# A change to a kernel

A Trainium2 kernel in Tile for eight cores. Each change is traced through the code before it is run; then its result is given, and at the end why.

## The inputs

From the reference program:

~~~python
kernel_name = 'mk_xattn_seq_d2_seqx_r8_9d7c83'
~~~

The reference program's inputs, by name, type and shape, before any split over the cores:

~~~text
x: bfloat16 [32, 64, 128]
ctx_768: bfloat16 [32, 64, 96]
L0_xattn_Wq1: bfloat16 [128, 1024]
L0_xattn_Wk1: bfloat16 [128, 1024]
L0_xattn_Wv1: bfloat16 [128, 1024]
L0_xattn_Wo1: bfloat16 [1024, 128]
L0_xattn_bo1: bfloat16 [128]
L0_xattn_Wq2: bfloat16 [128, 1024]
L0_xattn_Wk2: bfloat16 [96, 1024]
L0_xattn_Wv2: bfloat16 [96, 1024]
L0_xattn_Wo2: bfloat16 [1024, 128]
L0_xattn_bo2: bfloat16 [128]
L0_xattn_Wp: bfloat16 [128, 1024]
L0_xattn_bp: bfloat16 [1024]
L0_xattn_Wf: bfloat16 [512, 128]
L0_xattn_bf: bfloat16 [128]
L0_xattn_g1: bfloat16 [128]
L0_xattn_b1: bfloat16 [128]
L0_xattn_g2: bfloat16 [128]
L0_xattn_b2: bfloat16 [128]
L0_xattn_g3: bfloat16 [128]
L0_xattn_b3: bfloat16 [128]
L1_xattn_Wq: bfloat16 [128, 128]
L1_xattn_bq: bfloat16 [128]
L1_xattn_Wk: bfloat16 [96, 128]
L1_xattn_bk: bfloat16 [128]
L1_xattn_Wv: bfloat16 [96, 128]
L1_xattn_bv: bfloat16 [128]
L1_xattn_Wo: bfloat16 [128, 128]
L1_xattn_bo: bfloat16 [128]
L1_xattn_ln_g: bfloat16 [128]
L1_xattn_ln_b: bfloat16 [128]
L1_xattn_W1: bfloat16 [128, 512]
L1_xattn_b1: bfloat16 [512]
L1_xattn_W2: bfloat16 [512, 128]
L1_xattn_b2: bfloat16 [128]
~~~

## The kernel

This version passes the check below.

~~~python
import concourse.bass as bass
from concourse import mybir
BF = mybir.dt.bfloat16
F32 = mybir.dt.float32
ALU = mybir.AluOpType
ACT = mybir.ActivationFunctionType
AX = mybir.AxisListType
PSUM = bass.MemoryType.PSUM
CORES = ("core_a", "core_b", "hbm")
EPS = 1e-5
def input_shard_spec():
    return {"x": (CORES, None, None), "ctx_768": (CORES, None, None)}
ORDER = """
warm:P 0.0.L1:D 1.0.L1:D 0.0.L2:A 1.0.L2:A 0.0.L3:D prm1:P warm1:P eprm1:D 0.0.TR:P warm1:P 1.0.L3:D 0.0.H:D
1.0.TR:P 0.1.K0:P 1.0.H:A 0.1.Q0:P 0.1.eK0:A 0.1.Q1:P 0.1.eQ0:D 0.1.K1:P 0.1.eQ1:A 1.1.K1:P 1.1.Q0:P 0.1.eK1:D
1.1.eK1:A 1.1.V1:P 0.1.V0:P 1.1.eQ0:D 1.1.eV1:A 1.1.K0:P 0.1.S:P 0.1.eV0:A 1.1.eK0:D 0.1.T:P ctx:P 0.1.M0:D
1.1.Q1:P ectx:A 0.1.V1:P 1.1.eQ1:A 0.1.M1:D k1:P 0.2.K0:P 0.1.eV1:D 0.1.B0:P 0.2.eK0:A 0.1.B1:P ek1:D 1.1.S:P
0.1.X0:A 0.2.V0:P 0.1.X1:A 1.1.M1:D 0.1.U0:P 1.2.K0:P 0.2.eV0:A 0.2.K1:P 1.1.M0:D 0.1.U1:P 0.1.O:P 1.2.eK0:A
0.1.C:D 0.1.Wb:P 0.2.eK1:A 0.1.eO1:D 1.1.T:P 0.1.eO0:A 0.1.R1:P 0.1.R0:P 0.1.N1:D 1.1.B0:P 1.1.B1:P 0.1.N0:D
1.1.X0:A prm2:P 1.2.K1:P eprm2:D 1.1.X1:A 0.1.W0:P pb:D 1.2.eK1:D 1.1.U0:P 0.1.W1:P 1.1.U1:P 1.1.V0:P 0.1.La:D
bw1:P 1.1.C:D 1.1.eV0:A 0.1.L1:D 0.1.xb:D 1.1.R0:P sW1:D 0.1.L2:A ys:D 1.1.O:P ebw1:A 1.1.R1:P 0.1.L3:D
1.1.eO1:D 1.1.eO0:A bq:P 0.1.TR:P 1.2.V0:P 0.1.H:A ebq:D 0.2.V1:P 1.1.N1:D 1.2.V1:P 1.2.eV0:A 1.1.Wb:P 1.1.N0:D
0.2.Q1:P 0.2.eV1:A 0.2.Q0:P 0.2.eQ1:D 1.1.W0:P 0.2.eQ0:A WT:P 1.1.W1:P 1.2.eV1:A 0.2.S:P 1.1.La:D eWT:A 0.2.T:P
1.1.L1:D 0.2.M0:D 1.1.L2:A WW:P 0.2.M1:D 1.1.xb:A v1:P eWW:A 0.2.B0:P 1.1.L3:D ev1:D 0.2.B1:P 0.2.X0:A 1.1.TR:P
1.1.H:D 0.2.X1:A 0.2.U0:P 1.2.Q0:P 1.2.Q1:P 1.2.eQ0:D 0.2.O:P 1.2.eQ1:A 0.2.U1:P 0.2.eO1:D 0.2.Wb:P 0.2.eO0:A
1.2.S:P 0.2.C:D 1.2.T:P 1.2.M0:D 0.2.R0:P 0.2.R1:P 1.2.M1:D 1.2.B0:P 0.2.N0:D 1.2.X0:A 1.2.B1:P 0.2.N1:D
1.2.X1:A 1.2.U0:P 0.2.W0:P 0.2.W1:P PG1:A 1.2.U1:P 1.2.O:P 0.2.La:D 1.2.C:D 0.2.L1:D 0.2.xb:D 0.2.L2:G
0.3.GAb:P 1.2.eO1:D 1.2.eO0:A 1.2.R1:P 1.2.R0:P 0.2.L3:D 1.2.N1:D 0.3.AAb:P 1.2.N0:D 0.2.TR:P 1.2.Wb:P 0.2.H:A
1.2.W0:P 1.2.W1:P 0.3.GA:P 1.2.La:D 0.3.AA:P 0.3.G0:A 0.3.XT:P 1.2.L1:D 1.2.xb:D 0.3.G1:A 1.3.GAb:P 1.2.L2:G
0.3.eXT:D 0.3.Y0:D 1.3.XT:P 1.3.AAb:P 1.3.eXT:D 0.3.Xb:P 1.2.L3:D 0.3.X0_:P 0.3.Y1:D 1.2.TR:P 1.2.H:D 0.3.X1_:P
1.3.GA:P 0.3.eQ:A 1.3.AA:P 1.3.G0:A 0.3.T0:P 1.3.G1:A 0.3.T1:P 1.3.Y0:D 1.3.Xb:P 0.3.S1:P PE1:A 1.3.Y1:D
0.3.S0:P 0.3.M1:D 1.3.X0_:P 1.3.X1_:P 0.3.M0:D 1.3.eQ:A 0.3.B1:P 1.3.S0:P 0.3.X1:A 0.3.B0:P 1.3.M0:D 1.3.S1:P
0.3.X0:A 1.3.T0:P 1.3.M1:D 1.3.T1:P 1.3.B0:P 0.3.O0:P 1.3.X0:A 1.3.B1:P 0.3.O1:P 1.3.X1:A 1.3.O0:P wh1:P
0.3.rc:D 0.3.on:D PG2:A 1.3.O1:P 0.3.TO:P wh3:P 1.3.rc:D 0.3.eT:D 1.3.on:D 0.3.OP:P 1.3.TO:P wh3:P 0.3.La:D
1.3.eT:A 0.3.L1:D 0.3.xb:A 1.3.OP:P 0.3.L2:G 0.3.HPb0:P 0.3.LA:D 0.3.HPb1:P 1.3.La:D 0.3.TA:P wh1:P 1.3.L1:D
1.3.xb:A 0.3.eTA:D 1.3.HPb0:P 1.3.L2:G 1.3.LA:D 0.3.RT:P 1.3.HPb1:P 0.3.H:D 1.3.TA:P 1.3.eTA:A 1.3.RT:P
0.3.HP0:P 0.3.HP1:P 1.3.H:D 0.3.PR:P 0.3.J0:A 0.3.J1:A 1.3.HP1:P 0.3.Y20:P 1.3.HP0:P 1.3.J1:A 0.3.Y21:P
1.3.PR:P 1.3.J0:A 0.3.ey:D 1.3.Y20:P 1.3.Y21:P 1.3.ey:A
"""
def kernel(tc, ins, outs):
    nc = tc.nc
    out = outs[0][:, :, :].rearrange("b s d -> (b s) d")
    I = ins
    x_in = I["x"][:, :, :].rearrange("b s d -> (b s) d").rearrange("(t p) d -> p t d", p=128)
    c_in = I["ctx_768"][:, :, :].rearrange("b s d -> (b s) d").rearrange("(t p) d -> p t d", p=128)
    PE, AC, DV = mybir.EngineType.PE, mybir.EngineType.Activation, mybir.EngineType.DVE
    with (
        tc.tile_pool(name="w", bufs=1) as wp,
        tc.tile_pool(name="a", bufs=1) as ap,
        tc.tile_pool(name="t", bufs=2) as tp,
        tc.tile_pool(name="ps", bufs=6, space=PSUM) as pb,
        tc.tile_pool(name="pss", bufs=2, space=PSUM) as psm,
        tc.manual_schedule(engines={PE, AC, DV}),
    ):
        p1r = wp.tile([2, 128], BF, name="p1r")
        for i, key in enumerate(("g1", "b1")):
            nc.scalar.dma_start(out=p1r[i : i + 1, :], in_=I["L0_xattn_" + key][:].unsqueeze(0))
        nc.scalar.preload_act_table_set("natural_log_exp_and_others")
        def load(shape, src, nm, eng=nc.sync):
            t = wp.tile(shape, BF, name=nm)
            eng.dma_start(out=t[:], in_=src)
            return t
        def w2(key, r, c, nm):
            return load([r, c], I[key][:, :], nm)
        def wch(key, n, nm):
            return load([128, n, 128], I[key][:, :].rearrange("(c p) d -> p c d", p=128), nm)
        def row(t, r, off, key):
            n = I[key].shape[0]
            nc.sync.dma_start(out=t[r : r + 1, off : off + n], in_=I[key][:].unsqueeze(0))
        ident = wp.tile([128, 128], BF, name="ident")
        wz = wp.tile([128, 512], BF, name="wz")
        nc.vector.memset(wz[:], 0.0)
        p2r = wp.tile([8, 128], BF, name="p2r")
        br = wp.tile([128, 2176], BF, name="br")
        nc.vector.memset(br[:], 0.0)
        BO = {}
        off = 0
        for key, n in (("L0_xattn_bo1", 128), ("L0_xattn_bo2", 128), ("L0_xattn_bp", 1024), ("L0_xattn_bf", 128), ("L1_xattn_bo", 128), ("L1_xattn_b1", 512), ("L1_xattn_b2", 128)):
            BO[key] = off
            off += n
        def brow(key):
            row(br, 0, BO[key], key)
        xs0 = load([128, 2, 128], x_in, "x0")
        nc.gpsimd.memset(ident[:], 0.0)
        nc.gpsimd.affine_select(out=ident[:], in_=ident[:], compare_op=ALU.not_equal, fill=1.0, base=0, pattern=[[-1, 128]], channel_multiplier=1)
        Wq1 = w2("L0_xattn_Wq1", 128, 1024, "Wq1")
        Wk1 = w2("L0_xattn_Wk1", 128, 1024, "Wk1")
        ctx = load([128, 2, 96], c_in, "ctx")
        Wk2 = w2("L0_xattn_Wk2", 96, 1024, "Wk2")
        Wv1 = w2("L0_xattn_Wv1", 128, 1024, "Wv1")
        Wv2 = w2("L0_xattn_Wv2", 96, 1024, "Wv2")
        Wk = wp.tile([97, 128], BF, name="Wk")
        nc.sync.dma_start(out=Wk[0:96, :], in_=I["L1_xattn_Wk"][:, :])
        row(Wk, 96, 0, "L1_xattn_bk")
        Wo1 = wch("L0_xattn_Wo1", 8, "Wo1")
        Wv = wp.tile([97, 128], BF, name="Wv")
        nc.sync.dma_start(out=Wv[0:96, :], in_=I["L1_xattn_Wv"][:, :])
        row(Wv, 96, 0, "L1_xattn_bv")
        nc.gpsimd.dma_start(out=br[0:1, BO["L0_xattn_bo1"] : BO["L0_xattn_bo1"] + 128], in_=I["L0_xattn_bo1"][:].unsqueeze(0))
        for i, key in enumerate(("L0_xattn_g2", "L0_xattn_b2", "L0_xattn_g3", "L0_xattn_b3", "L1_xattn_ln_g", "L1_xattn_ln_b", "L1_xattn_bq", "L0_xattn_bf")):
            nc.gpsimd.dma_start(out=p2r[i : i + 1, :], in_=I[key][:].unsqueeze(0))
        Wq2 = w2("L0_xattn_Wq2", 128, 1024, "Wq2")
        Wo2 = wch("L0_xattn_Wo2", 8, "Wo2")
        brow("L0_xattn_bo2")
        Wp = w2("L0_xattn_Wp", 128, 1024, "Wp")
        brow("L0_xattn_bp")
        Wf = wch("L0_xattn_Wf", 4, "Wf")
        brow("L0_xattn_bf")
        Wq = w2("L1_xattn_Wq", 128, 128, "Wq")
        Wo = w2("L1_xattn_Wo", 128, 128, "Wo")
        brow("L1_xattn_bo")
        W1 = w2("L1_xattn_W1", 128, 512, "W1")
        brow("L1_xattn_b1")
        W2 = wch("L1_xattn_W2", 4, "W2")
        brow("L1_xattn_b2")
        epst = wp.tile([128, 1], F32, name="epst")
        nc.vector.memset(epst[:], EPS)
        ind = wp.tile([128, 2], BF, name="ind")
        nc.vector.memset(ind[:], 0.0)
        nc.vector.memset(ind[0:64, 0:1], 1.0)
        nc.vector.memset(ind[64:128, 1:2], 1.0)
        e0 = wp.tile([128, 128], BF, name="e0")
        nc.vector.memset(e0[:], 0.0)
        nc.vector.memset(e0[0:1, :], 1.0)
        ctxT = ap.tile([97, 256], BF, name="ctxT")
        nc.vector.memset(ctxT[96:97, :], 1.0)
        kmask = wp.tile([128, 16], F32, name="kmask")
        nc.gpsimd.memset(kmask[:], 1.0)
        nc.gpsimd.affine_select(out=kmask[:], in_=kmask[:], compare_op=ALU.is_ge, fill=0.0, base=0, pattern=[[-8, 16]], channel_multiplier=1)
        nc.gpsimd.affine_select(out=kmask[:], in_=kmask[:], compare_op=ALU.is_ge, fill=0.0, base=7, pattern=[[8, 16]], channel_multiplier=-1)
        v1 = ap.tile([128, 4, 8, 2, 9], BF, name="v1")
        nc.gpsimd.memset(v1[:], 0.0)
        nc.gpsimd.memset(v1[0:64, :, :, 0, 8:9], 1.0)
        nc.gpsimd.memset(v1[64:128, :, :, 1, 8:9], 1.0)
        def big(nm, dt=F32):
            return pb.tile([128, 512], dt, name=nm, tag="b")
        def small(nm, shape, dt=F32):
            return psm.tile(shape, dt, name=nm, tag="s")
        mm = nc.tensor.matmul
        def scopy(o, i):
            nc.scalar.copy(o, i)
        def vcopy(o, i):
            nc.vector.tensor_copy(o, i)
        prm = wp.tile([128, 10], F32, name="prm")
        G1, B1, G2, B2, G3, B3, G4, B4, BQ = [prm[:, i : i + 1] for i in range(9)]
        BFF = prm[:, 9:10]
        RS = "3"
        X = {}
        STEP = {}
        cp = {"A": scopy, "D": vcopy}
        def step(name):
            def reg(f):
                STEP[name] = f
                return f
            return reg
        def tmp(nm, shape, dt=BF):
            X["count"] = X.get("count", 0) + 1
            return ap.tile(shape, dt, name=f"{nm}_{X['count']}")
        def par_rows(par):
            return slice(64 * par, 64 * par + 64)
        def bn(src, nm, st=None):
            st = st or tmp("st" + nm, [128, 6], F32)
            nc.vector.bn_stats(st[:, 0:6], src)
            mv = tmp("mv" + nm, [128, 2], F32)
            nc.vector.bn_aggr(mv[:], st[:])
            return mv
        RB = ap.tile([128, 4, 2, 4, 2], BF, name="RB")
        ones = wp.tile([128, 128], BF, name="ones")
        nc.gpsimd.memset(ones[:], 1.0)
        ys = [ap.tile([128, 128], BF, name=f"y{p}") for p in range(2)]
        mhalf = wp.tile([128, 1], F32, name="mhalf")
        nc.gpsimd.memset(mhalf[:], -0.5)
        stats = {}
        for q in ("0.2.", "1.2.", "0.3.", "1.3."):
            stats[q] = ap.tile([128, 9], F32, name="st" + q.replace(".", "_"))
            nc.gpsimd.memset(stats[q][:, 6:8], 0.0)
            nc.gpsimd.memset(stats[q][:, 8:9], 128 * 1e-5)
        def rstd(mv, nm, e="A"):
            rs = tmp("rs" + nm, [128, 1], F32)
            rq = tmp("rq" + nm, [128, 1], BF if nm == "t" else F32)
            if e == "G":
                nc.gpsimd.tensor_tensor(rq[:], mv[:, 1:2], mhalf[:], ALU.pow)
                return rq
            nc.scalar.activation(rs[:], mv[:, 1:2], ACT.Ln, bias=epst[:])
            nc.scalar.activation(rq[:], rs[:], ACT.Exp, scale=-0.5)
            return rq
        def bn_steps(q, src):
            def la(e):
                X[q + "st"] = st = stats.get(q) or tmp("st", [128, 6], F32)
                nc.vector.bn_stats(st[:, 0:6], X[q + src][:])
            def l1(e):
                X[q + "mv"] = mv = tmp("mv", [128, 2], F32)
                nc.vector.bn_aggr(mv[:], X[q + "st"][:])
            STEP[q + "La"], STEP[q + "L1"] = la, l1
        def ln_rest(q, src, g, b):
            def l3(e):
                X[q + "xn"] = xn = tmp("xn", [128, 128])
                nc.vector.tensor_scalar(xn[:], src(), X[q + "mv"][:, 0:1], X[q + "rq"][:], ALU.subtract, ALU.mult)
            def tr(e):
                X[q + "tr"] = t = small("tr", [128, 128], BF)
                nc.tensor.transpose(t[:], X[q + "xn"][:], ident[:])
            def h(e):
                X[q + "h"] = hT = tmp("hT", [128, 128])
                if e == "D":
                    nc.vector.tensor_scalar(hT[:], X[q + "tr"][:], g, b, ALU.mult, ALU.add)
                else:
                    nc.scalar.activation(hT[:], X[q + "tr"][:], ACT.Identity, scale=g, bias=b)
            STEP[q + "L3"], STEP[q + "TR"], STEP[q + "H"] = l3, tr, h
        def ln_t(q):
            def la(e):
                X[q + "xa"] = xa = tmp("xa", [128, 128])
                nc.vector.tensor_scalar(xa[:], X[q + "xb"][:], X[q + "mv"][:, 0:1], None, ALU.subtract)
            def ta(e):
                X[q + "ta"] = t = small("ta", [128, 128], BF)
                nc.tensor.transpose(t[:], X[q + "xa"][:], ident[:])
            def eta(e):
                X[q + "xcT"] = t = tmp("xcT", [128, 128])
                cp[e](t[:], X[q + "ta"][:])
            def rt(e):
                X[q + "rt"] = t = small("rt", [128, 128], BF)
                nc.tensor.transpose(t[:], X[q + "rq"][:].broadcast_to([128, 128]), ident[:])
            def h(e):
                X[q + "h"] = hT = tmp("hT", [128, 128])
                nc.vector.tensor_tensor(hT[:], X[q + "xcT"][:], X[q + "rt"][:], ALU.mult)
            for k, f in (("LA", la), ("TA", ta), ("eTA", eta), ("RT", rt), ("H", h)):
                STEP[q + k] = f
        @step("ctx")
        def _(e):
            X["ct"] = ct = small("ct", [96, 256], BF)
            for t in range(2):
                nc.tensor.transpose(ct[:, 128 * t : 128 * t + 128], ctx[:, t, :], ident[:])
        @step("ectx")
        def _(e):
            scopy(ctxT[0:96, :], X["ct"][:])
        def params(nm, rows, n, at):
            def a(e):
                X[nm] = t = small("tpr", [128, n], BF)
                nc.tensor.transpose(t[:], rows[:], ident[0:n, 0:n])
            def b(e):
                vcopy(prm[:, at : at + n], X[nm][:])
            STEP[nm], STEP["e" + nm] = a, b
        params("prm1", p1r, 2, 0)
        params("prm2", p2r, 8, 2)
        Wps = wp.tile([128, 1024], BF, name="Wps")
        W1s = wp.tile([128, 512], BF, name="W1s")
        for nm, o, w, gain in (("sWp", Wps, Wp, G3), ("sW1", W1s, W1, G4)):
            STEP[nm] = lambda e, o=o, w=w, gain=gain: nc.vector.tensor_scalar(o[:], w[:], gain, None, ALU.mult)
        @step("pb")
        def _(e):
            X["pb"] = t = tmp("pb", [128, 8])
            vcopy(t[:], prm[:, 2:10])
        def bias_row(nm, W, c0, col, at):
            def a(e):
                X[nm] = t = big(nm)
                mm(t[:], X["pb"][:, col : col + 1].broadcast_to([128, 128]), W[:, c0 : c0 + 512], start=True, stop=False)
                mm(t[:], e0[:], br[:, at : at + 512], start=False, stop=True)
            def b(e):
                cp[e](br[0:1, at : at + 512], X[nm][0:1, :])
            STEP[nm], STEP["e" + nm] = a, b
        bias_row("bp0", Wp, 0, 3, BO["L0_xattn_bp"])
        bias_row("bp1", Wp, 512, 3, BO["L0_xattn_bp"] + 512)
        bias_row("bw1", W1, 0, 5, BO["L1_xattn_b1"])
        km = ap.tile([128, 4, 8, 2, 64], BF, name="km")
        @step("k1")
        def _(e):
            X["k1"] = t = small("k1ps", [128, 256])
            mm(t[:], Wk[:], ctxT[:], start=True, stop=True)
        @step("ek1")
        def _(e):
            k1 = ap.tile([128, 256], BF, name="k1")
            vcopy(k1[:], X["k1"][:])
            for j in range(8):
                for par in range(2):
                    h = 2 * j + par
                    nc.gpsimd.tensor_scalar(km[:, :, j, par, :], k1[:].rearrange("p (b k) -> p b k", b=4), kmask[:, h : h + 1], None, ALU.mult)
        @step("v1")
        def _(e):
            X["v1"] = t = small("v1ps", [128, 4, 64])
            Wvr = Wv[:, :].rearrange("p (j a d) -> p a j d", a=2, d=8)
            for b in range(4):
                for par in range(2):
                    mm(t[par_rows(par), b, :].rearrange("p (j d) -> p j d", j=8), ctxT[:, 64 * b : 64 * b + 64], Wvr[:, par], start=True, stop=True)
        @step("ev1")
        def _(e):
            for par in range(2):
                r = par_rows(par)
                vcopy(v1[r, :, :, par, 0:8], X["v1"][r].rearrange("p b (j d) -> p b j d", j=8))
        ysum = wp.tile([128, 128], BF, name="ysum")
        nc.gpsimd.memset(ysum[:], 0.0)
        @step("ys")
        def _(e):
            t = tmp("ys", [1, 128], F32)
            row_ = lambda key: br[0:1, BO[key] : BO[key] + 128]
            nc.vector.tensor_tensor(t[:], row_("L1_xattn_b2"), row_("L1_xattn_bo"), ALU.add)
            nc.vector.tensor_tensor(ysum[0:1, :], t[:], row_("L0_xattn_bf"), ALU.add)
        @step("WT")
        def _(e):
            X["WT"] = t = small("wt", [128, 4, 128], BF)
            for c in range(4):
                nc.tensor.transpose(t[:, c, :], Wf[:, c, :], ident[:])
        @step("eWT")
        def _(e):
            X["WfT"] = t = tmp("WfT", [128, 4, 128])
            cp[e](t[:], X["WT"][:])
        @step("WW")
        def _(e):
            X["WWp"] = t = big("ww")
            for c in range(4):
                mm(t[:, 128 * c : 128 * c + 128], X["WfT"][:, c, :], Wq[:], start=True, stop=True)
        @step("eWW")
        def _(e):
            X["WW"] = t = tmp("WW", [128, 4, 128])
            cp[e](t[:].rearrange("p c d -> p (c d)"), X["WWp"][:])
        @step("bq")
        def _(e):
            X["bqp"] = t = small("bq", [128, 1])
            mm(t[:], Wq[:], X["pb"][:, 7:8], start=True, stop=True)
        @step("ebq")
        def _(e):
            X["BQ"] = t = tmp("bq2", [128, 1], F32)
            nc.vector.tensor_tensor(t[:], X["bqp"][:], BQ, ALU.add)
        def heads(q, nm, W, rhs):
            X[q + nm] = None
            def make(h):
                def a(e):
                    X[q + nm + "p" + str(h)] = ps = big(nm + "p")
                    for j in range(4):
                        c = 4 * h + j
                        mm(ps[:, 128 * j : 128 * j + 128], W[:, 128 * c : 128 * c + 128], rhs(), start=True, stop=True)
                def b(e):
                    if X[q + nm] is None:
                        X[q + nm] = tmp(nm, [128, 8, 128])
                    cp[e](X[q + nm][:, 4 * h : 4 * h + 4, :], X[q + nm + "p" + str(h)][:].rearrange("p (j t) -> p j t", j=4))
                STEP[q + nm + str(h)], STEP[q + "e" + nm + str(h)] = a, b
            make(0)
            make(1)
        def values(q, W, hT):
            X[q + "V"] = None
            def make(h):
                cs = slice(512 * h, 512 * h + 512)
                def a(e):
                    X[q + "Vp" + str(h)] = ps = big("Vp")
                    mm(ps[:], hT(), W[:, cs], start=True, stop=True)
                def b(e):
                    if X[q + "V"] is None:
                        X[q + "V"] = tmp("V", [128, 1024])
                    cp[e](X[q + "V"][:, cs], X[q + "Vp" + str(h)][:])
                STEP[q + "V" + str(h)], STEP[q + "eV" + str(h)] = a, b
            make(0)
            make(1)
        def softmax_steps(q, scale, by_par):
            X[q + "n"] = X[q + "P"] = None
            def make(h):
                def m(e):
                    if X[q + "n"] is None:
                        X[q + "n"] = tmp("nm", [128, 8, 2])
                    n, S = X[q + "n"], X[q + "S"][h][:]
                    if by_par:
                        o, i = n[:, :, h], S.rearrange("p (j k) -> p j k", j=8)
                    else:
                        o, i = n[:, 4 * h : 4 * h + 4, :], S.rearrange("p (j a k) -> p j a k", a=2, j=4)
                    nc.vector.tensor_reduce(o, i, axis=AX.X, op=ALU.max, negate=True)
                def bc(e):
                    n, ST = X[q + "n"], X[q + "T"][h]
                    if by_par:
                        for j in range(8):
                            for b in range(2):
                                r = par_rows(b)
                                mm(ST[r, 64 * j : 64 * j + 64], n[:, j, h : h + 1].broadcast_to([128, 64]), ident[:, r], start=False, stop=True, skip_group_check=True)
                        return
                    for jj in range(4):
                        j = 4 * h + jj
                        for par in range(2):
                            mm(ST[par_rows(par), 128 * jj : 128 * jj + 128], n[:, j, par : par + 1].broadcast_to([128, 64]), ident[:], start=False, stop=True, skip_group_check=True)
                def ex(e):
                    if X[q + "P"] is None:
                        X[q + "P"] = tmp("P", [128, 8, 128] if not by_par else [128, 2, 512])
                    P = X[q + "P"]
                    o = P[:, h, :] if by_par else P[:, 4 * h : 4 * h + 4, :].rearrange("p j t -> p (j t)")
                    nc.scalar.activation(o, X[q + "T"][h][:], ACT.Exp, scale=scale)
                STEP[q + f"M{h}"], STEP[q + f"B{h}"], STEP[q + f"X{h}"] = m, bc, ex
            make(0)
            make(1)
        def attention(q, K, Wo_t, bo, resid, g, b_):
            QK = lambda: (X[q + "Q"], K())
            @step(q + "S")
            def _(e):
                X[q + "S"] = S = [big("S") for _ in range(2)]
                QT, KT = QK()
                for j in range(8):
                    for b in range(2):
                        for par in range(2):
                            r, tk = par_rows(par), par_rows(b)
                            mm(S[par][tk, 64 * j : 64 * j + 64], QT[r, j, tk], KT[r, j, tk], start=True, stop=True)
            @step(q + "T")
            def _(e):
                X[q + "T"] = ST = [big("T") for _ in range(2)]
                QT, KT = QK()
                for j in range(8):
                    for b in range(2):
                        for par in range(2):
                            r, tk = par_rows(par), par_rows(b)
                            mm(ST[par][tk, 64 * j : 64 * j + 64], KT[r, j, tk], QT[r, j, tk], start=(j == 0), stop=False, skip_group_check=True)
            softmax_steps(q, 0.125, True)
            def make(h):
                def u(e):
                    if q + "sm" not in X:
                        X[q + "sm"] = small("sm", [128, 2, 4, 2])
                    for jp in range(4):
                        mm(X[q + "sm"][:, h, jp, :], X[q + "P"][:, h, 128 * jp : 128 * jp + 128], ind[:], start=True, stop=True)
                def eo(e):
                    X[q + f"Os{h}"] = Os = tmp(f"Os{h}", [128, 512])
                    cp[e](Os[:], X[q + f"O{h}"][:])
                def rr(e):
                    X[q + f"R{h}"] = R = big("R", BF)
                    for jp in range(4):
                        for par in range(2):
                            nc.tensor.transpose(R[par_rows(par), 128 * jp : 128 * jp + 128], X[q + "rb"][:, par, jp, h : h + 1].broadcast_to([128, 64]), ident[:])
                def nn(e):
                    if q + "On" not in X:
                        X[q + "On"] = tmp("On", [128, 8, 2, 64])
                    v = lambda t: t.rearrange("p (j t) -> p j t", j=8)
                    nc.vector.tensor_tensor(X[q + "On"][:, :, h, :], v(X[q + f"R{h}"][:]), v(X[q + f"Os{h}"][:]), ALU.mult)
                def w(e):
                    for jj in range(4):
                        j = 4 * h + jj
                        mm(X[q + "xo"][:], X[q + "On"][:, j].rearrange("p b t -> p (b t)"), Wo_t[:, j, :], start=False, stop=(h == 1 and jj == 3))
                for k, f in (("U", u), ("eO", eo), ("R", rr), ("N", nn), ("W", w)):
                    STEP[q + k + str(h)] = f
            make(0)
            make(1)
            @step(q + "C")
            def _(e):
                X[q + "rb"] = RB[:, 2 * int(q[0]) + int(q[2]) - 1]
                with nc.allow_low_precision(reason="softmax denominators feed a bf16 matmul"):
                    nc.vector.reciprocal(X[q + "rb"], X[q + "sm"][:])
            @step(q + "O")
            def _(e):
                O = [big("O") for _ in range(2)]
                X[q + "O0"], X[q + "O1"] = O
                V, P = X[q + "V"], X[q + "P"]
                for j in range(8):
                    for par in range(2):
                        for b in range(2):
                            k, c0 = par_rows(b), 64 * (2 * j + par)
                            mm(O[b][par_rows(par), 64 * j : 64 * j + 64], V[k, c0 : c0 + 64], P[k, par, 64 * j : 64 * j + 64], start=True, stop=True)
            @step(q + "Wb")
            def _(e):
                X[q + "xo"] = xo = small("xo", [128, 128])
                mm(xo[:], e0[:], br[:, BO[bo] : BO[bo] + 128], start=True, stop=False)
                mm(xo[:], ident[:], resid(), start=False, stop=False)
            bn_steps(q, "xo")
            @step(q + "L2")
            def _(e):
                X[q + "rq"] = rstd(X[q + "mv"], "t" if q[2] in RS else "", e)
            @step(q + "xb")
            def _(e):
                X[q + "xb"] = xb = tmp("xb", [128, 128])
                cp[e](xb[:], X[q + "xo"][:])
            if q[2] in RS:
                ln_t(q)
            else:
                ln_rest(q, lambda: X[q + "xb"][:], g, b_)
        def ff_steps(name, q, W, hT, lo, bo):
            def fb(e):
                X[q + name] = ps = big(name)
                for c in range(4):
                    f = BO[bo] + lo + 128 * c
                    mm(ps[:, 128 * c : 128 * c + 128], br[:, f : f + 128], e0[:], start=(c == 0), stop=False, skip_group_check=True)
            def fm(e):
                for c in range(4):
                    f = lo + 128 * c
                    mm(X[q + name][:, 128 * c : 128 * c + 128], W[:, f : f + 128], hT(), start=False, stop=True, skip_group_check=True)
            STEP[q + name + "b"], STEP[q + name] = fb, fm
        def ff_halves(q, W, hT, bo):
            def make(h):
                def fb(e):
                    X[q + f"HP{h}"] = ps = big("HP")
                    for c in range(2):
                        f = BO[bo] + 256 * h + 128 * c
                        mm(ps[:, 128 * c : 128 * c + 128], br[:, f : f + 128], e0[:], start=(c == 0), stop=False, skip_group_check=True)
                def fm(e):
                    for c in range(2):
                        f = 256 * h + 128 * c
                        mm(X[q + f"HP{h}"][:, 128 * c : 128 * c + 128], W[:, f : f + 128], hT(), start=False, stop=True, skip_group_check=True)
                STEP[q + f"HPb{h}"], STEP[q + f"HP{h}"] = fb, fm
            make(0)
            make(1)
        def tail(p):
            q, a2 = f"{p}.3.", f"{p}.2."
            ff_steps("GA", q, Wps if "2" in RS else Wp, lambda: X[a2 + "h"][:], 512, "L0_xattn_bp")
            ff_steps("AA", q, Wps if "2" in RS else Wp, lambda: X[a2 + "h"][:], 0, "L0_xattn_bp")
            ff_halves(q, W1s if "3" in RS else W1, lambda: X[q + "h"][:], "L1_xattn_b1")
            def make(h):
                cs = slice(256 * h, 256 * h + 256)
                def g(e):
                    X[q + f"gs{h}"] = gs = tmp(f"gs{h}", [128, 256])
                    nc.scalar.activation(gs[:], X[q + "GA"][:, cs], ACT.Gelu)
                def y(e):
                    X[q + f"u{h}"] = u = tmp(f"u{h}", [128, 2, 128])
                    nc.vector.tensor_tensor(u[:].rearrange("p c t -> p (c t)"), X[q + "AA"][:, cs], X[q + f"gs{h}"][:], ALU.mult)
                def xx(e):
                    for c in range(2):
                        mm(X[q + "qp"][:], X["WW"][:, 2 * h + c, :], X[q + f"u{h}"][:, c, :], start=False, stop=(h == 1 and c == 1))
                def s(e):
                    X.setdefault(q + "S", [None, None])[h] = S = big("S")
                    for b in range(2):
                        mm(S[par_rows(b), :], X[q + "Q"][:, par_rows(b)], km[:, 2 * p + b, 4 * h : 4 * h + 4, :, :].rearrange("p j a k -> p (j a k)"), start=True, stop=True)
                def st(e):
                    X.setdefault(q + "T", [None, None])[h] = ST = big("T")
                    for jj in range(4):
                        for b in range(2):
                            c = 128 * jj + 64 * b
                            mm(ST[:, c : c + 64], km[:, 2 * p + b, 4 * h + jj, :, :].rearrange("p a k -> p (a k)"), X[q + "Q"][:, par_rows(b)], start=(jj == 0 and b == 0), stop=False, skip_group_check=True)
                def o(e):
                    if q + "o3" not in X:
                        X[q + "o3"] = small("o3", [128, 8, 18])
                    for j in range(4 * h, 4 * h + 4):
                        for b in range(2):
                            mm(X[q + "o3"][par_rows(b), j, :], X[q + "P"][:, j, par_rows(b)], v1[:, 2 * p + b, j, :, :].rearrange("p a d -> p (a d)"), start=True, stop=True)
                def jg(e):
                    X[q + f"hs{h}"] = hs = tmp(f"hs{h}", [128, 2, 128])
                    nc.scalar.activation(hs[:].rearrange("p c t -> p (c t)"), X[q + f"HP{h}"][:, 0:256], ACT.Gelu)
                def y2(e):
                    for c in range(2):
                        mm(X[q + "yp"][:], X[q + f"hs{h}"][:, c, :], W2[:, 2 * h + c, :], start=False, stop=(h == 1 and c == 1))
                for k, f in (("G", g), ("Y", y), ("S", s), ("T", st), ("O", o), ("J", jg), ("Y2", y2)):
                    STEP[q + k + str(h)] = f
                STEP[q + f"X{h}_"] = xx
            make(0)
            make(1)
            @step(q + "XT")
            def _(e):
                X[q + "xt"] = t = small("xt", [128, 128], BF)
                nc.tensor.transpose(t[:], X[a2 + "xb"][:], ident[:])
            @step(q + "eXT")
            def _(e):
                X[q + "x2T"] = t = tmp("x2T", [128, 128])
                cp[e](t[:], X[q + "xt"][:])
            @step(q + "Xb")
            def _(e):
                X[q + "qp"] = qp = small("qp", [128, 128])
                mm(qp[:], Wq[:], X[q + "x2T"][:], start=True, stop=False)
            @step(q + "eQ")
            def _(e):
                X[q + "Q"] = t = tmp("Q3", [128, 128])
                if e == "D":
                    nc.vector.tensor_scalar(t[:], X[q + "qp"][:], X["BQ"][:], None, ALU.add)
                else:
                    nc.scalar.activation(t[:], X[q + "qp"][:], ACT.Identity, bias=X["BQ"][:])
            softmax_steps(q, 8.0**-0.5, False)
            @step(q + "rc")
            def _(e):
                X[q + "rc"] = rc = tmp("rc", [128, 16, 1], F32)
                nc.vector.reciprocal(rc[:], X[q + "o3"][:].rearrange("p j (a d) -> p (j a) d", a=2)[:, :, 8:9])
            @step(q + "on")
            def _(e):
                X[q + "on"] = on = tmp("on3", [128, 16, 8])
                nc.vector.tensor_tensor(on[:], X[q + "o3"][:].rearrange("p j (a d) -> p (j a) d", a=2)[:, :, 0:8], X[q + "rc"][:].broadcast_to([128, 16, 8]), ALU.mult)
            @step(q + "TO")
            def _(e):
                X[q + "to"] = t = small("tro", [128, 128], BF)
                nc.tensor.transpose(t[:], X[q + "on"][:].rearrange("p h d -> p (h d)"), ident[:])
            @step(q + "eT")
            def _(e):
                X[q + "oT"] = t = tmp("oT", [128, 128])
                cp[e](t[:], X[q + "to"][:])
            @step(q + "OP")
            def _(e):
                bo = BO["L1_xattn_bo"]
                X[q + "op"] = op = small("op", [128, 128])
                mm(op[:], e0[:], br[:, bo : bo + 128], start=True, stop=False)
                mm(op[:], X[q + "oT"][:], Wo[:], start=False, stop=True)
            bn_steps(q, "op")
            @step(q + "L2")
            def _(e):
                X[q + "rq"] = rstd(X[q + "mv"], "t" if q[2] in RS else "", e)
            if "3" in RS:
                @step(q + "xb")
                def _(e):
                    X[q + "xb"] = t = tmp("ob", [128, 128])
                    cp[e](t[:], X[q + "op"][:])
                ln_t(q)
            else:
                ln_rest(q, lambda: X[q + "op"][:], G4, B4)
            @step(q + "PR")
            def _(e):
                X[q + "yp"] = yp = small("yp", [128, 128])
                mm(yp[:], e0[:], ysum[:], start=True, stop=False)
                mm(yp[:], ident[:], X[a2 + "xb"][:], start=False, stop=False)
                for c in range(4):
                    mm(yp[:], X[q + f"u{c // 2}"][:, c % 2, :], Wf[:, c, :], start=False, stop=False)
                mm(yp[:], X[q + "oT"][:], Wo[:], start=False, stop=False)
            @step(q + "ey")
            def _(e):
                X[q + "y"] = y = ys[int(q[0])]
                cp[e](y[:], X[q + "yp"][:])
        for p in range(2):
            s = str(p)
            toks = slice(128 * p, 128 * p + 128)
            STEP[s + ".0.L1"] = lambda e, p=p, s=s: X.__setitem__(s + ".0.mv", bn(xs0[:, p, :], "0"))
            STEP[s + ".0.L2"] = lambda e, s=s: X.__setitem__(s + ".0.rq", rstd(X[s + ".0.mv"], "0"))
            ln_rest(s + ".0.", lambda p=p: xs0[:, p, :], G1, B1)
            q1, q2 = s + ".1.", s + ".2."
            h0 = lambda s=s: X[s + ".0.h"][:]
            cT = lambda toks=toks: ctxT[0:96, toks]
            heads(q1, "Q", Wq1, h0)
            heads(q1, "K", Wk1, h0)
            values(q1, Wv1[:, :], h0)
            attention(q1, lambda q=q1: X[q + "K"], Wo1, "L0_xattn_bo1", lambda p=p: xs0[:, p, :], G2, B2)
            heads(q2, "Q", Wq2, lambda q=q1: X[q + "h"][:])
            heads(q2, "K", Wk2, cT)
            values(q2, Wv2[:, :], cT)
            attention(q2, lambda q=q2: X[q + "K"], Wo2, "L0_xattn_bo2", lambda q=q1: X[q + "xb"][:], G3, B3)
            tail(p)
        for nm, tab in (("PG1", "gelu_and_others"), ("PE1", "natural_log_exp_and_others"), ("PG2", "gelu_and_others")):
            STEP[nm] = lambda e, tab=tab: nc.scalar.preload_act_table_set(tab)
        def warm(n, cols):
            t = big("warm")
            for _ in range(n):
                mm(t[:, 0:cols], wz[:, 0:128], wz[:, 0:cols], start=True, stop=True)
        STEP["warm"] = lambda e: warm(7, 512)
        STEP["warm1"] = lambda e: warm(1, 256)
        for n in range(1, 5):
            STEP[f"wm{n}"] = lambda e, n=n: warm(n, 512)
        for n in range(1, 10):
            STEP[f"wh{n}"] = lambda e, n=n: warm(n, 256)
        for tok in ORDER.split():
            nm, e = tok.split(":")
            STEP[nm](e)
            if nm == "1.3.G0":
                flat = RB[:].rearrange("p a b c d -> p (a b c d)")
                cl = ap.tile([128, 64], BF, name="cl")
                ne = ap.tile([128, 64], BF, name="ne")
                nc.gpsimd.tensor_scalar(cl[:], flat, 2.0**-64, None, ALU.is_ge)
                nc.gpsimd.tensor_scalar(ne[:], flat, 2.0**64, None, ALU.is_le)
                nc.gpsimd.tensor_tensor(ne[:], ne[:], cl[:], ALU.mult)
            if nm == "1.3.O1":
                fp = small("fl", [128, 64])
                mm(fp[:], ones[:], ne[:], start=True, stop=True)
            if nm == "1.3.rc":
                fi = ap.tile([128, 1], mybir.dt.int32, name="fi")
                nc.vector.tensor_reduce(fi[:], fp[:], axis=AX.X, op=ALU.min)
        bad = nc.values_load(fi[0:1, 0:1], skip_runtime_bounds_check_because="only compared with a constant")
        with tc.If(bad < 128):
            nc.vector.memset(ys[0][:], 0.0)
        every = [[ap.tile([16, 8, 4, 128], BF, name=f"every{p}{c}") for c in range(2)] for p in range(2)]
        o5 = out.rearrange("(r h c p t) f -> h c p r (t f)", h=2, c=2, p=16, t=4)
        with tc.collective(replica_groups=[list(range(8))], shared_outs=[e[:] for ev in every for e in ev], sems=4) as cc:
            for p, T in ((0, "0"), (1, "1")):
                for c in range(2):
                    cc.remote_dma_broadcast_einops(every[p][c][:], X[T + ".3.y"][64 * c : 64 * c + 64, :], remote_sem=cc.sems[2 * p + c], repeat="R (p t) f -> S p R t f", sizes={"t": 4})
            for p, T in ((0, "0"), (1, "1")):
                for c in range(2):
                    cc.wait_inc(cc.sems[2 * p + c], 16, acquire=[every[p][c][:]])
        for p, T in ((0, "0"), (1, "1")):
            for c in range(2):
                nc.sync.dma_start(out=o5[p, c], in_=every[p][c][:].rearrange("p r t f -> p r (t f)"))
~~~

## The check

Each version is built for the chip and then run in the instruction-level simulator with its race detector on. The run must end, and the outputs must be finite and agree with the reference within bounds. A version can fail by a data race, a semaphore race, a deadlock, NaN or inf, wrong values, a read of memory that it has not written, or a refusal by the build. The simulator fills memory that was never written with NaN and refuses most reads of bytes that still belong to an earlier tile. Tile gives a tile its slot at its first write; tiles of one tag take their slots in the order in which the code first writes them, while other ready work may be reordered; a deadlock over slots is found when the kernel is built.

## Change 1, to the kernel above

~~~diff
--- before.py
+++ after.py
@@ -155,7 +155,13 @@
             return reg
         def tmp(nm, shape, dt=BF):
             X["count"] = X.get("count", 0) + 1
-            return ap.tile(shape, dt, name=f"{nm}_{X['count']}")
+            made = X["tiles"].setdefault((X["now"].rstrip("01"), nm), [])
+            if X["again"] and made:
+                return made.pop(0)
+            t = ap.tile(shape, dt, name=f"{nm}_{X['count']}")
+            if not X["again"]:
+                made.append(t)
+            return t
         def par_rows(par):
             return slice(64 * par, 64 * par + 64)
         def bn(src, nm, st=None):
@@ -625,8 +631,11 @@
             STEP[f"wm{n}"] = lambda e, n=n: warm(n, 512)
         for n in range(1, 10):
             STEP[f"wh{n}"] = lambda e, n=n: warm(n, 256)
+        fresh = dict(X)
+        X["again"], X["tiles"] = False, {}
         for tok in ORDER.split():
             nm, e = tok.split(":")
+            X["now"] = nm
             STEP[nm](e)
             if nm == "1.3.G0":
                 flat = RB[:].rearrange("p a b c d -> p (a b c d)")
@@ -643,7 +652,18 @@
                 nc.vector.tensor_reduce(fi[:], fp[:], axis=AX.X, op=ALU.min)
         bad = nc.values_load(fi[0:1, 0:1], skip_runtime_bounds_check_because="only compared with a constant")
         with tc.If(bad < 128):
-            nc.vector.memset(ys[0][:], 0.0)
+            for k in [k for k in X if k[:2] in ("0.", "1.")]:
+                if k in fresh:
+                    X[k] = fresh[k]
+                else:
+                    del X[k]
+            X["again"] = True
+            STEP["PE1"]("A")
+            for tok in ORDER.split():
+                nm, e = tok.split(":")
+                if nm[:2] in ("0.", "1.") or nm in ("PG1", "PE1", "PG2"):
+                    X["now"] = nm
+                    STEP[nm](e)
         every = [[ap.tile([16, 8, 4, 128], BF, name=f"every{p}{c}") for c in range(2)] for p in range(2)]
         o5 = out.rearrange("(r h c p t) f -> h c p r (t f)", h=2, c=2, p=16, t=4)
         with tc.collective(replica_groups=[list(range(8))], shared_outs=[e[:] for ev in every for e in ev], sems=4) as cc:
~~~

### Trace

**Step 1. Diff hunks.**
- Hunk 1: `tmp` files each tile in `X["tiles"]` under `(X["now"].rstrip("01"), nm)`. When `X["again"]` is true it pops a recorded tile instead of making one. It touches SBUF tiles of pool `a`.
- Hunk 2: `fresh = dict(X)` is taken before the ORDER loop, `again` and `tiles` are initialised, and `X["now"] = nm` is set per token.
- Hunk 3: the body of `tc.If(bad < 128)` no longer clears `ys[0]`. It resets the "0."/"1." keys, then emits all per-half steps again, plus `PE1`, `PG1` and `PG2`. It touches PSUM tags `b` (6 slots) and `s` (2), the `tmp` tiles, `RB`, `stats` and `ys`.

**Step 2. Is `tmp` called before `X["tiles"]` exists?** Its callers are step functions and `bn`/`rstd`, which run only inside steps. `heads`, `values` and `softmax_steps` only store `None` at definition time. `X["again"], X["tiles"] = False, {}` precedes the loop, and `X["now"] = nm` precedes each step. The lone `STEP["PE1"]("A")` runs with a stale `now`, but it only preloads a table. No KeyError arises.

**Step 3. Tags.** The new line `t = ap.tile(..., name=...)` uses one variable name in a bufs=1 pool. If the tag came from the variable, all temporaries would share one slot. `load` has the same form, `t = wp.tile(shape, BF, name=nm)`, with many simultaneously live weights in a bufs=1 pool. They could not coexist under one tag, so the explicit name gives the tag. `name` stays unique through the count.

**Step 4. Do the keys match on the second pass?**
- First trip: `0.0.L1` gives key "0.0.L" with names `st0` and `mv0`. `0.0.L2` does not end in 0 or 1 after its 2, so the key is "0.0.L2" with `rs0`, `rq0`. Both recur identically.
- Middle: tile `K` is made in whichever of `0.1.eK0`, `0.1.eK1` runs first. Both reduce to "0.1.eK", and the relative order is kept. `P` under "0.1.X" and `nm` under "0.1.M" behave likewise. For half 1, `1.1.eK1` precedes `1.1.eK0` in both passes.
- Last: `1.3.J1` makes `hs1`, then `1.3.J0` makes `hs0`. Both share key part "1.3.J" but differ in `nm`.
- `0.3.X0_` strips nothing and makes no tile. `0.2.L2:G` makes `rst` and `rqt`, and both are popped in order.

Every list of a per-half step holds exactly as many tiles as are popped, with the same shape and dtype, so SBUF does not grow.

**Step 5. State reset.** Keys such as `0.1.sm`, `0.1.On`, `0.3.o3`, `0.3.S` and `0.3.T` were not in `fresh`, so they are deleted. Then `if q + "sm" not in X` makes a new PSUM tile rather than reusing the old one. `0.1.K`, `Q`, `V`, `n` and `P` return to `None`. The key list is built before deletion, so iteration is safe. Every key of X is a string, so `k[:2]` works. Globals `pb`, `WW` and `BQ` have no "0."/"1." prefix and survive.

**Step 6. Who writes what the second pass reads under those names?** `0.0.H` sets `X["0.0.h"]` before `0.1.K0`. `0.2.K0` reads `ctxT`, written by `ectx` in the first pass and left unchanged. `S` and `T` of layer 3 read `km`; `O` reads `v1`. Those are written once. `br` is changed in place by `ebw1`; a repeat would add the bias twice, but `bw1` and `ebw1` fail the filter `nm[:2] in ("0.", "1.")`. `ysum`, `Wps`-related reads and `W1s`: `RS = "3"`, so layer 3 reads `W1s`, written by `sW1`, and `Wp` directly. `stats[q]` columns 6 to 8 are constants, and columns 0 to 5 are rewritten by `bn_stats`. No input is consumed destructively.

**Step 7. Does the second run overwrite something still being read?** It overwrites `hT`, `P`, `RB` and others. `RB` was read by the `cl`/`ne` operations, and the old temporaries by the first pass. These are the same tile objects, so Tile sees the WAR and WAW accesses, and everything in the If is scheduled as one unit. The broadcast reads `X["0.3.y"]`, which is `ys[0]` again, so it is ordered after the branch. If the branch is skipped, the first-pass values remain.

**Step 8. PSUM slots inside the branch.** Could dropping `ctx`, `k1`, `bq`, warm and `fl` tiles make two slots of tag `s` deadlock? Take the strict case, where each tile waits for the one two before.
- First: `0.0.tr`, `1.0.tr`; then `0.1.sm` needs `0.0.H`, earlier. `0.1.xo` needs `1.0.H`, earlier.
- `1.1.sm` needs `0.1.C`, earlier. `0.1.tr` needs `0.1.xb`, earlier. `1.1.xo` needs `1.1.C`, earlier.
- Middle: `1.2.sm` needs `0.2.C`; `0.2.tr` needs `0.2.xb`; `1.3.xt` needs `1.2.xb`; `1.2.tr` needs `1.3.eXT`; `1.3.qp` needs `0.3.eQ`. All stand earlier in ORDER.
- Late: `0.3.op` needs `1.3.on`, directly before it. `0.3.rt` needs `1.3.xb`; `1.3.yp` needs `1.3.H`. All are earlier.

Tag `b` keeps its order with only warm and bias tiles removed, so its live count does not rise. At entry, the last outer small tiles are the two `yp`, read by `ey`. The branch rewrites `ys`, so it follows those reads. No cycle is visible.

**Step 9. PSUM accumulation bits.** Each group in the branch repeats its own start: `T` has `start=(j == 0)` per half of partitions and per tile, and `GAb` starts at `c == 0`. `Wb`, `Xb` and `PR` start before their accumulating matmuls. The skipped steps only own other tiles. A `start` clears the bank of a separate tile, so no open group is lost.

**Step 10. Activation tables.** The outer code ends on `gelu_and_others` after `PG2`. The branch opens with `PE1`, so `0.0.L2` finds Ln and Exp. `PG1` comes after `1.2.X1`, before `0.3.G0`; `PE1` precedes `0.3.X1`; `PG2` precedes `0.3.J0`. No function-specific activation follows the branch.

**Step 11. Operands and branch engines.** The emitted instructions are those of the first pass. GpSimd gets only the `pow` on SBUF tiles, never PSUM. The register `bad` comes from `values_load` without an engine restriction, so nothing printed limits the branch to VectorE, which alone did work in it before. Its handling of allocations under `manual_schedule` is not printed.

**Step 12. Is the branch taken?** `ne` is 1 where a reciprocal lies in [2^-64, 2^64]. The ones matmul sums 128 partitions to exactly 128, so `bad < 128` is false for ordinary softmax sums. Outputs then equal those of the passing version. If it were taken, the same computation would reproduce the first-pass values.

**Step 13. Weighing.** No race, stale read or wrong value was found on either path. The riskiest new access is the first write of a PSUM tile inside the branch (`0.0.TR`, then `0.1.K0`). It is closed by the deletion of old keys and by every earlier reader preceding it in ORDER. The remaining doubt is a build refusal or slot deadlock over allocations inside the conditional. The forecast is a pass.

Verdict before the run: it passes the check (chance of passing: 73 in 100).

### Result

The version passed the check.

## Why change 1 passed

A near version deadlocked:

~~~text
concourse.bass_interp.DeadlockException: Deadlock detected!
Tile fl_1483 (needed by I-1484, InstMatmult from kernel.py::640) is waiting for a slot of tag 's' of pool 'pss' (bufs=2); all of that tag's slots are held by o3_1431, o3_1459.
If the tiles on a line above must be live at the same time, raise bufs= for their tag or give some of them another tag.
Core 0, ins I-1486, InstMatmult from kernel.py::563 deadlocked waiting for instruction I-1484, InstMatmult from kernel.py::640 to start in instruction I-1486
Core 0, ins I-1488, InstMatmult from kernel.py::621 deadlocked waiting for instruction I-1486, InstMatmult from kernel.py::563 to start in instruction I-1488
[cut]
~~~

From that version to this one:

~~~diff
--- before.py
+++ after.py
@@ -156,5 +156,11 @@
         def tmp(nm, shape, dt=BF):
             X["count"] = X.get("count", 0) + 1
-            return ap.tile(shape, dt, name=f"{nm}_{X['count']}")
+            made = X["tiles"].setdefault((X["now"].rstrip("01"), nm), [])
+            if X["again"] and made:
+                return made.pop(0)
+            t = ap.tile(shape, dt, name=f"{nm}_{X['count']}")
+            if not X["again"]:
+                made.append(t)
+            return t
         def par_rows(par):
             return slice(64 * par, 64 * par + 64)
@@ -626,6 +632,9 @@
         for n in range(1, 10):
             STEP[f"wh{n}"] = lambda e, n=n: warm(n, 256)
+        fresh = dict(X)
+        X["again"], X["tiles"] = False, {}
         for tok in ORDER.split():
             nm, e = tok.split(":")
+            X["now"] = nm
             STEP[nm](e)
             if nm == "1.3.G0":
@@ -644,12 +653,15 @@
         bad = nc.values_load(fi[0:1, 0:1], skip_runtime_bounds_check_because="only compared with a constant")
         with tc.If(bad < 128):
-            for k in ("0.1.sm", "1.1.sm", "0.2.sm", "1.2.sm"):
-                X.pop(k)
-            for p in "01":
-                for k in ("1.On", "2.On", "3.m"):
-                    X.pop(f"{p}.{k}", None)
+            for k in [k for k in X if k[:2] in ("0.", "1.")]:
+                if k in fresh:
+                    X[k] = fresh[k]
+                else:
+                    del X[k]
+            X["again"] = True
+            STEP["PE1"]("A")
             for tok in ORDER.split():
                 nm, e = tok.split(":")
-                if nm[0] in "01" or nm in ("PG1", "PE1", "PG2"):
+                if nm[:2] in ("0.", "1.") or nm in ("PG1", "PE1", "PG2"):
+                    X["now"] = nm
                     STEP[nm](e)
         every = [[ap.tile([16, 8, 4, 128], BF, name=f"every{p}{c}") for c in range(2)] for p in range(2)]
~~~

The easiest place to break was the `s` tag of pool `pss`, with `bufs=2`. In the first pass, `fl` is written after `1.3.O1`, when the two `o3` tiles are the newest in that tag. It can have a slot because `0.3.on`, the last reader of the first `o3`, already stands before it in ORDER.

The second pass must therefore not touch those tiles. `o` allocates only under `if q + "o3" not in X`. The near version popped the `sm` and `On` keys and the keys `0.3.m` and `1.3.m`, which no step sets, but no `o3` key. Its branch would write and read the first-pass `o3` tiles again, so both stayed live until after the branch. The branch depends on `fi`, which is reduced from `fl`. The message says the same: `fl_1483` waits while `o3_1431` and `o3_1459` hold all slots.

Here `del X[k]` removes every "0." and "1." key absent from `fresh`, `o3` included, so the branch gets new `o3` tiles and the old ones are released at their first-pass readers. The others are rebuilt in ORDER, where each earlier `s` tile has been read before the tile two later needs its slot. SBUF temporaries are reused through `made.pop(0)`, which adds no space.

The rule comes from the message and the code. Whether the simulator took the branch is not printed.

On a chip. No chip run of this version is shown, and a pass in the simulator leaves that open.

The trace in hindsight. Step 5 decided it: old keys are deleted, so `o3` is made anew. Step 8 then walked the waits of tag `s` correctly, but no step asked what a kept `o3` would do to `fl` outside the branch, which is the near version's fault.

Step 8 is false where it says that tag `b` loses "only warm and bias tiles": the step `WW` also makes a `big` tile, and the branch skips it. The warm tiles are in tag `b`, not in tag `s`, and the branch also skips the small tiles of `prm1`, `prm2`, `v1` and `WT`. Its conclusion is unchanged.

Step 13 is false where it says that the deletion of old keys makes the first PSUM writes of `0.0.TR` and `0.1.K0` safe: both steps make a new tile unconditionally. The deletion matters for the guarded PSUM tiles `sm` and `o3`.

Step 4 is false where it says "`0.2.L2:G` makes `rst` and `rqt`": `RS` is "3" and `q[2]` is "2", so the suffix is empty and the names are `rs` and `rq`. The matching still holds.

Step 11 left unprinted how the builder treats allocations inside the conditional; the pass settles that this program builds without a slot deadlock. It does not settle the values on the taken branch, since step 12 expects the branch to be skipped: not run, as far as is printed.

To carry over. When steps are emitted a second time inside a branch, check every dictionary key that guards an allocation. A PSUM tile kept from the first pass stays live into the branch, and can starve a tile of the same tag on which the branch condition depends.
